# A change to a kernel

A Trainium2 kernel in raw Bass. Each change is traced through the code before it is run; then its result is given, and at the end why.

## The inputs

From the reference program:

~~~python
kernel_name = 'mk_decoder_preln_d1_seqx_r4_f0cea7'
~~~

The reference program's inputs, by name, type and shape:

~~~text
x: float32 [4, 1024, 256]
ctx_768: float32 [4, 77, 192]
L0_attn_W_in: float32 [1088, 256]
L0_attn_dw_weight: float32 [512, 4]
L0_attn_dw_bias: float32 [512]
L0_attn_W_bc: float32 [4096, 512]
L0_attn_W_out: float32 [256, 512]
L0_attn_skip: float32 [512]
L0_attn_A_log: float32 [32, 32]
L0_attn_dt_bias: float32 [32]
L0_xattn_wq: float32 [256, 256]
L0_xattn_bq: float32 [256]
L0_xattn_wk: float32 [192, 256]
L0_xattn_bk: float32 [256]
L0_xattn_wv: float32 [192, 256]
L0_xattn_bv: float32 [256]
L0_xattn_wo: float32 [256, 256]
L0_xattn_bo: float32 [256]
L0_ffn_sW1: float32 [1, 256, 1024]
L0_ffn_sb1: float32 [1, 1024]
L0_ffn_sW2: float32 [1, 1024, 256]
L0_ffn_sb2: float32 [1, 256]
L0_ffn_rW1: float32 [15, 256, 512]
L0_ffn_rb1: float32 [15, 512]
L0_ffn_rW2: float32 [15, 512, 256]
L0_ffn_rb2: float32 [15, 256]
L0_ffn_gW: float32 [256, 15]
L0_ffn_gb: float32 [15]
~~~

## The kernel

This version passes the check below. Parts that the changes do not touch are left out, as marked.

~~~python
from contextlib import ExitStack
import numpy as np
import concourse.bass as bass
# ... lines 4 to 9 stand in the diff
P = 128
B, T, DM = 4, 1024, 256
NTOK = B * T
DI, H, N, DH = 512, 32, 32, 16
KCONV = 4
L = 64
CH = 4
UT = CH * L
NU = NTOK // UT
TT = UT // P
NT = NTOK // P
UPB = T // UT
G, J = 8, 4
# ... lines 23 to 25 left out
class Signal:
    def __init__(self, sem, per):
        self.sem, self.per = sem, per
    def wait(self, eng, u, k):
        eng.wait_ge(self.sem, k if u is None else u * self.per + k)
def constants():
    c = {}
    c["ident"] = np.eye(P, dtype=np.float32)
    jn = np.arange(P) // N
    c["sel4"] = (jn[:, None] == np.arange(J)[None]).astype(np.float32)
    c["blockd"] = (jn[:, None] == (np.arange(J * DH) // DH)[None]).astype(np.float32)
    h = np.arange(64) % H
    c["selh"] = (h[:, None, None] == (np.arange(G)[:, None] * J + jn[None])[None]).astype(np.float32)
    c["causal"] = (np.arange(L)[None] >= (np.arange(P) % L)[:, None]).astype(np.float32)
    r = np.ones((P, 2 * CH * L), np.float32)
    r[:, ::L] = 0
    c["resetm"] = r
    c["contm"] = np.tile((np.arange(NU) % UPB != 0).astype(np.float32)[None], (P, 1))
# ... lines 44 to 49 stand in the diff
PA = PT // P
PBANKS = 5
SV, SW = 16.0, 64.0
PRING = [("xT", 0), ("xT", 1)] + [("val", m) for m in range(4)] + [("par",)]
PRING += [("gate", a) for a in range(PA)] + [("vt", a) for a in range(PA)]
PIDX = {k: i for i, k in enumerate(PRING)}
assert len(PRING) % PBANKS == 0
def projections(nc, d, x, st):
    with ExitStack() as ctx:
        def sb(name, shape, dt=F32):
            return ctx.enter_context(nc.sbuf_tensor("p_" + name, shape, dt))
        def ps(name, shape):
            return ctx.enter_context(nc.psum_tensor("pp_" + name, shape, F32))
        def sem(name):
            return ctx.enter_context(nc.semaphore("p_" + name))
        ident = sb("ident", [P, P])
# ... lines 66 to 71 left out
        mv = sb("mv", [P, NT, 2])
        std = sb("std", [P, NT])
        rstd = sb("rstd", [P, NT])
        xn = sb("xn", [P, 2, PA, DM])
        xnt = sb("xnt", [P, 2, PT])
# ... lines 77 to 86 left out
        w_loaded = sem("w_loaded")
        NW = 4
# ... lines 89 to 93 left out
        xn_ready = Signal(sem("xn_ready"), 1)
# ... lines 95 to 104 left out
        stored = [Signal(sem(f"stored{i}"), 16 * 4) for i in range(2)]
        w_in = sem("w_in")
# ... lines 107 to 120 left out
        block = ctx.enter_context(nc.Block())
        @block.sync
        def _(sp):
            sp.dma_start(xt[:], x.rearrange("(n p) m -> p n m", p=P)).then_inc(x_in, 16)
            for dst, src in ((ident[:], d["ident"]), (win[:], d["W_in"].rearrange("(k p) o -> p k o", p=P)),
                             (convw[:], d["dw_weight"].rearrange("(k p) c -> p k c", p=P)),
                             (convb[:], d["conv_bias"])):
                sp.dma_start(dst, src).then_inc(w_loaded, 16)
            def body(u, par, i):
                raw_ready.wait(sp, u, 1)
                for q in range(2):
                    sp.dma_start(st["raw"][q, bass.ds(i, 1), :, par * PT:(par + 1) * PT].rearrange("a h t -> h (a t)"),
                                 rawp[q * H:(q + 1) * H, :]).then_inc(raw_out.sem, 16)
                sg_ready.wait(sp, u, PA)
                sp.dma_start(st["sg"].rearrange("(u a p) m -> u p a m", a=PA, p=P)[u], sg[:, par]) \
                    .then_inc(stored[par].sem, 16)
                vtok_ready.wait(sp, u, 2 * PA)
                sp.dma_start(st["vtok"].rearrange("(u a p) m -> u p a m", a=PA, p=P)[u], vtok[:, par]) \
                    .then_inc(stored[par].sem, 16)
                vlo_ready.wait(sp, u, 1)
                for v in range(2):
                    sp.dma_start(st["vhl"][2 * u + v], vhl[:, par, :, :, v * UT:(v + 1) * UT]) \
                        .then_inc(stored[par].sem, 16)
            passes(sp, body)
            for s in stored:
                sp.wait_ge(s.sem, 64 * (NPASS // 2) + 64)
            sp.wait_ge(raw_out.sem, 32 * NPASS + 32)
        @block.tensor
        def _(pe):
            pe.wait_ge(w_loaded, 16 * NW)
            def body(u, par, i):
# ... lines 152 to 159 left out
                xn_ready.wait(pe, u, 1)
# ... lines 161 to 192 left out
        def _(act):
# ... lines 194 to 201 left out
            def body(u, par, i):
# ... lines 203 to 227 left out
        def _(pool):
            for i in range(DI // P):
                pool.dma_start(wf[:], wv[i]).then_inc(w_in, 16)
                pool.wait_ge(w_in, 16 * i + 16)
                nc.gpsimd.tensor_scalar(whl[:, 0], wf[:], SW, None, ALU.mult).then_inc(whi_ready, 1)
                pool.wait_ge(whi_ready, 2 * i + 1)
                nc.gpsimd.tensor_scalar(wf[:], wf[:], SW, None, ALU.mult).then_inc(whi_ready, 1)
                pool.wait_ge(whi_ready, 2 * i + 2)
                nc.gpsimd.tensor_tensor(whl[:, 1], wf[:], whl[:, 0], ALU.subtract).then_inc(wlo_ready, 1)
                pool.wait_ge(wlo_ready, i + 1)
                pool.dma_start(wov[i], whl[:]).then_inc(w_out, 16)
                pool.wait_ge(w_out, 16 * i + 16)
        @block.vector
        def _(dve):
# ... lines 242 to 257 left out
            def body(u, par, i):
                dve.sem_clear(step)
                chain = [0]
                def link(ins):
                    chain[0] += 1
                    ins.then_inc(step, 1)
                    dve.wait_ge(step, chain[0])
# ... lines 265 to 289 left out
def parameters(nc, d, st):
    with ExitStack() as ctx:
        def sb(name, shape):
            return ctx.enter_context(nc.sbuf_tensor("q_" + name, shape, F32))
        def sem(name):
            return ctx.enter_context(nc.semaphore("q_" + name))
        NC = T // L
        ident = sb("ident", [P, P])
# ... lines 298 to 300 left out
        ones = sb("ones", [P, T])
# ... lines 302 to 312 left out
        stored = sem("stored")
        step = sem("step")
        block = ctx.enter_context(nc.Block())
        @block.sync
        def _(sp):
            sp.dma_start(ident[:], d["ident"]).then_inc(loaded, 16)
            sp.dma_start(dtb[:], d["dt_bias_b"]).then_inc(loaded, 16)
            for q in range(2):
                sp.dma_start(raw[:, q, :], st["raw"][q].rearrange("b h t -> (b h) t")).then_inc(loaded, 16)
            sp.wait_ge(q_ready, 1)
            for b in range(B):
                r = slice(b * H, (b + 1) * H)
                us = slice(b * UPB, (b + 1) * UPB)
                for q in range(4):
                    sp.dma_start(st["q4"][us, q].rearrange("c h t -> h c t"),
                                 q4[r, q].rearrange("h (c t) -> h c t", c=UPB)).then_inc(stored, 16)
                sp.dma_start(st["qend"][us].rearrange("u h c -> h u c"),
                             qx[r].rearrange("h (u c) -> h u c", u=UPB)).then_inc(stored, 16)
            sp.wait_ge(pts_ready, 6)
            sp.dma_start(st["ptok"].rearrange("(b c) p q a h -> p (b c) (q a h)", b=B),
                         pts[:].rearrange("p b c q a h -> p (b c) (q a h)")).then_inc(stored, 16)
            sp.wait_ge(stored, 16 * (5 * B + 1))
        @block.tensor
        def _(pe):
            pe.wait_ge(loaded, 64)
            pe.wait_ge(q_ready, 1)
            for q in range(3):
                for n in range(8):
                    mm = pe.transpose(tp[:, 2 * q + n // 4, n % 4, :], qd[:, q, n * P:(n + 1) * P], ident[:])
                    if n % 4 == 3:
                        mm.then_inc(t_full, 1)
        @block.scalar
        def _(act):
            act.wait_ge(loaded, 64)
            nc.scalar.activation(raw[:, 0, :], raw[:, 0, :], ACT.Exp, bias=dtb[:, 0:1]).then_inc(act_ready, 1)
            nc.scalar.activation(raw[:, 1, :], raw[:, 1, :], ACT.Tanh, scale=0.5).then_inc(act_ready, 1)
            for q in range(3):
                for half in range(2):
                    act.wait_ge(t_full, 2 * q + half + 1)
                    for a in range(TT):
                        ins = nc.scalar.copy(
                            pts[:, :, 2 * half:2 * half + 2, q, a, :],
                            tp[:, 2 * q + half, a::TT, :].rearrange("p c (b h) -> p b c h", b=B))
                    ins.then_inc(pts_ready, 1)
        @block.vector
        def _(dve):
            V = nc.vector
            chain = [0]
            def link(ins):
                chain[0] += 1
                ins.then_inc(step, 1)
                dve.wait_ge(step, chain[0])
# ... lines 365 to 405 left out
def mixer(nc, d, st, x, x1):
    with ExitStack() as ctx:
        def sb(name, shape, dt=F32):
            return ctx.enter_context(nc.sbuf_tensor(name, shape, dt))
        def ps(name, shape):
            return ctx.enter_context(nc.psum_tensor(name, shape, F32))
        def sem(name):
            return ctx.enter_context(nc.semaphore(name))
        ident = sb("ident", [P, P])
# ... lines 415 to 472 left out
        yp_bank = ps("yp", [P, 512])
        ssp = ssp_bank[:, 0:G * TT * 2 * J].rearrange("p (g a v j) -> p g a v j", g=G, a=TT, v=2)
        yp = yp_bank[:, 0:TT * J * DH].rearrange("p (a e) -> p a e", a=TT)
        kp = ps("kp", [P, 4, 512])
        w_loaded = sem("w_loaded")
        NW = 12
# ... lines 479 to 506 left out
        h_ready = Signal(sem("h_ready"), 4 * CH + 1)
# ... lines 508 to 532 left out
        block = ctx.enter_context(nc.Block())
# ... lines 534 to 593 left out
        def _(pe):
# ... lines 595 to 733 left out
        def _(act):
# ... lines 735 to 738 left out
            def coefs(o, g):
                for q in range(2):
                    src = o[:, q * UT:(q + 1) * UT].rearrange("p (c t) -> p c t", c=CH)
                    dst = coef[:, :, q, g * CH:(g + 1) * CH].rearrange("p t c -> p c t")
# ... lines 743 to 749 left out
            with act.Fori(0, NU) as u:
# ... lines 751 to 767 left out
                for s in range(G + 2):
# ... lines 769 to 774 left out
                    if s >= 2:
# ... lines 776 to 779 left out
                        for odd in range(2):
                            o = take(("G", g, odd))
                            for j in range(J):
                                r = slice(N * j, N * j + N)
                                src = o[r, 0:TT * 2 * J * DH].rearrange("p (a v e) -> p a v e", a=TT, v=2)
# ... lines 785 to 812 left out
        def _(pool):
# ... lines 814 to 864 left out
        def _(dve):
            chain = [0]
            def link(ins):
                chain[0] += 1
                ins.then_inc(step, 1)
                dve.wait_ge(step, chain[0])
# ... lines 871 to 881 left out
            with dve.Fori(0, NU) as u:
# ... lines 883 to 913 left out
                def input_side(g):
# ... lines 915 to 920 left out
                    V.tensor_tensor(bt[:, g, 1, :], m2[:, 0, :], m1[:, 0, :], ALU.subtract).then_inc(bt_ready.sem, 1)
                    bt_ready.wait(dve, u, g + 1)
                for s in range(G + 1):
# ... lines 924 to 933 left out
                    if s % 2 == 1:
# ... lines 935 to 937 left out
                        V.tensor_tensor_scan(pi, resetm[:], pi, 0.0, ALU.mult, ALU.add).then_inc(scan_ready.sem, 1)
# ... lines 939 to 954 left out
                def output_side(g):
# ... lines 956 to 964 left out
                    V.tensor_tensor(ct[:, g % 3], ct[:, g % 3], m2[:], ALU.add).then_inc(ct_ready.sem, 1)
                    ct_ready.wait(dve, u, g + 1)
                def mask(g):
                    k_ready.wait(dve, u, g + 1)
                    if g == 0:
                        h_ready.wait(dve, u, h_ready.per)
# ... lines 971 to 992 left out
                o_ready.wait(dve, u, TT)
                V.tensor_tensor(x1s[:], kp[:, 0:TT, 0:DM], x1s[:], ALU.add).then_inc(x1_ready.sem, 1)
def attention(nc, d, x, x1):
    st = {k: nc.dram_tensor(k + "_scratch", shape, dt).ap() for k, shape, dt in (
        ("raw", (2, B, H, T), F32), ("sg", (NTOK, DI), F32), ("vtok", (NTOK, DI), F32),
        ("vhl", (NU, P, 2, 4, UT), F16), ("whl", (P, 2, 4, H * 4 * N), F16),
        ("q4", (NU, 4, H, UT), F32), ("qend", (NU, H, CH), F32), ("ptok", (NU, P, 3, TT, H), F32))}
    projections(nc, d, x, st)
    parameters(nc, d, st)
    mixer(nc, d, st, x, x1)
# ... lines 1003 to 1009 stand in the diff
    for s in range(XT + 3):
        if 1 <= s <= XT:
            tiles.append(("O", s - 1))
        if 2 <= s <= XT + 1:
            tiles.append(("oT", s - 2))
        if s >= 3:
            tiles.append(("out", s - 3))
    return tiles
XRING = cross_ring()
XIDX = {k: i for i, k in enumerate(XRING)}
assert len(XRING) % 2 == 0
def cross_attention(nc, d, x1, xres):
    with ExitStack() as ctx:
        def sb(name, shape):
            return ctx.enter_context(nc.sbuf_tensor("x_" + name, shape, F32))
        def ps(name, shape):
            return ctx.enter_context(nc.psum_tensor("xp_" + name, shape, F32))
        def sem(name):
            return ctx.enter_context(nc.semaphore("x_" + name))
        ident = sb("ident", [P, P])
        parity = sb("parity", [P, 2])
        ones = sb("ones", [1, P])
# ... lines 1032 to 1048 left out
        mv = sb("mv", [P, XT, 2])
        std = sb("std", [P, XT])
        rstd = sb("rstd", [P, XT])
        xn = sb("xn", [P, XT, DM])
        xnt = sb("xnt", [P, 2, T])
        qt = sb("qt", [P, 2, T])
        mx = sb("mx", [P, 2, 4, 4])
# ... lines 1056 to 1063 left out
        w_loaded = sem("w_loaded")
        NW = 13
        eps_ready = sem("eps_ready")
# ... lines 1067 to 1072 left out
        rstd_ready = Signal(sem("rstd_ready"), 1)
        xn_ready = Signal(sem("xn_ready"), XT)
# ... lines 1075 to 1095 left out
        block = ctx.enter_context(nc.Block())
        @block.sync
        def _(sp):
            for dst, src in (
                    (ident[:], d["ident"]), (parity[:], d["parity"]), (ones[:], d["onesrow"]),
                    (wq[:], d["wq"].rearrange("(k p) o -> p k o", p=P)),
                    (wo[:], d["wo"].rearrange("(k p) o -> p k o", p=P)),
                    (wka[:], d["wk"][0:P]), (wkb[:], d["wk"][P:DC]), (wva[:], d["wv"][0:P]), (wvb[:], d["wv"][P:DC]),
                    (bq[:], d["bq"]), (bk[:], d["bk"]), (bv[:], d["bv"]), (bo[:], d["bo"])):
                sp.dma_start(dst, src).then_inc(w_loaded, 16)
            sp.sem_inc(kv_taken.sem, 1)
            with sp.Fori(0, B) as b:
                kv_taken.wait(sp, b, 1)
                sp.dma_start(xres[:, bass.ds(b * XT, XT), :], x1v[:, bass.ds(b * XT, XT), :]).then_inc(x_in.sem, 16)
                sp.dma_start(ca[:], d["ctxT"][bass.ds(b, 1), 0:P].rearrange("a p s -> p (a s)")).then_inc(c_in.sem, 16)
                sp.dma_start(cb[:], d["ctxT"][bass.ds(b, 1), P:DC].rearrange("a p s -> p (a s)")) \
                    .then_inc(c_in.sem, 16)
        @block.tensor
        def _(pe):
            pe.wait_ge(w_loaded, 16 * NW)
            pe.wait_ge(eps_ready, 2)
            with pe.Fori(0, B) as b:
# ... lines 1118 to 1133 left out
                pe.matmul(o[0:SK, 0:DM], ones[:, 0:SK], bv[:], start=False, stop=True).then_inc(ring_full.sem, 1)
# ... lines 1135 to 1153 left out
                for s in range(XT + 3):
# ... lines 1155 to 1189 left out
                    if s >= 3:
# ... lines 1191 to 1195 left out
                        pe.matmul(o[:, 0:DM], ones[:], bo[:], start=False, stop=True).then_inc(ring_full.sem, 1)
                x2_ready.wait(pe, b, XT)
        @block.scalar
        def _(act):
            act.wait_ge(w_loaded, 16 * NW)
            act.wait_ge(eps_ready, 2)
            with act.Fori(0, B) as b:
# ... lines 1203 to 1207 left out
                for m in range(2):
                    nc.scalar.activation(kraw[:, m, :], o[:, m * SK:(m + 1) * SK], ACT.Identity,
                                         bias=bk[:, m:m + 1]).then_inc(kraw_ready.sem, 1)
# ... lines 1211 to 1214 left out
                nc.scalar.activation(std[:], mv[:, :, 1], ACT.Sqrt, bias=epsln[:, 0:1]).then_inc(std_ready.sem, 1)
# ... lines 1216 to 1224 left out
                for s in range(XT + 2):
                    if 1 <= s <= XT:
                        i = s - 1
                        for q in range(4):
# ... lines 1229 to 1231 left out
                            nc.scalar.activation(pt[:, i % 2, 4 * q:4 * q + 4, :],
                                                 ptp[0:SK, q % 2, :].rearrange("p (h t) -> p h t", h=4),
                                                 ACT.Exp, scale=DQ ** -0.5).then_inc(pt_ready.sem, 1)
# ... lines 1235 to 1240 left out
        def _(dve):
            V = nc.vector
            V.memset(epsln[:], EPS_LN).then_inc(eps_ready, 1)
            V.memset(va[:], 1.0).then_inc(eps_ready, 1)
            dve.wait_ge(w_loaded, 16 * NW)
            with dve.Fori(0, B) as b:
# ... lines 1247 to 1256 left out
                V.reciprocal(rstd[:], std[:]).then_inc(rstd_ready.sem, 1)
                rstd_ready.wait(dve, b, 1)
                for i in range(XT):
                    V.tensor_scalar(xn[:, i, :], xres[:, bass.ds(b * XT + i, 1), :].rearrange("p a m -> p (a m)"),
                                    mv[:, i, 0:1], rstd[:, i:i + 1], ALU.subtract, ALU.mult).then_inc(xn_ready.sem, 1)
# ... lines 1262 to 1265 left out
                for s in range(XT + 3):
                    if s < XT:
                        s_full.wait(dve, b, s + 1)
                        sc = sp_[:, :, 0:4 * SK].rearrange("p r (q k) -> p r q k", q=4)
                        V.tensor_reduce(mx[:, s % 2], sc, AX.X, ALU.max).then_inc(mx_ready.sem, 1)
# ... lines 1271 to 1274 left out
                    if 1 <= s <= XT:
# ... lines 1276 to 1278 left out
                        V.reciprocal(rec[:], o[:, :, DQ]).then_inc(rec_ready.sem, 1)
                        rec_ready.wait(dve, b, i + 1)
                        V.tensor_tensor(osb[:, i % 2].rearrange("p (h e) -> p h e", h=16), o[:, :, 0:DQ],
                                        rec[:].unsqueeze(2).broadcast_to([P, 16, DQ]), ALU.mult) \
                            .then_inc(o_ready.sem, 1)
                    if s >= 3:
                        i = s - 3
                        ring_full.wait(dve, b, XIDX[("out", i)] + 1)
                        xr = xres[:, bass.ds(b * XT + i, 1), :].rearrange("p a m -> p (a m)")
                        V.tensor_tensor(xr, ring[:, XIDX[("out", i)] % 2, 0:DM], xr, ALU.add).then_inc(x2_ready.sem, 1)
        @block.gpsimd
        def _(pool):
# ... lines 1291 to 1345 stand in the diff
        b2_full = sem("b2_full")
        w_in = [sem(f"w_in{i}") for i in range(2)]
        h_full = sem("h_full")
# ... lines 1349 to 1360 stand in the diff
            def load(e, par):
                sp.dma_start(w1[:, par], d["W1"][bass.ds(e, 1)].rearrange("a (k p) f -> p (a k) f", p=P)) \
                    .then_inc(w_in[par], 16)
# ... lines 1364 to 1385 stand in the diff
            for i in range(NT):
                pe.wait_ge(xn_ready, i + 1)
# ... lines 1388 to 1394 stand in the diff
                if i >= 2:
                    pe.wait_ge(lg_ready, i - 1)
                o = yp[:, i % 2, 0:NE]
# ... lines 1398 to 1409 stand in the diff
                        pe.wait_ge(acc_ready, i - 2)
# ... lines 1411 to 1440 stand in the diff
            nc.scalar.activation(std[:], mv[:, :, 1], ACT.Sqrt, bias=epsln[:, 0:1]).then_inc(std_ready, 1)
            act.wait_ge(w_loaded, 16 * NW)
            for i in range(NT):
                act.wait_ge(xt_full, i + 1)
                nc.scalar.copy(xnt[:, :, i * P:(i + 1) * P], hp[:, i % 2, 0:2 * P].rearrange("p (k t) -> p k t", k=2)) \
                    .then_inc(xnt_ready, 1)
# ... lines 1447 to 1475 stand in the diff
            chain = [0]
            def link(ins):
# ... lines 1478 to 1485 stand in the diff
            link(ins)
            for i in range(NT):
                ins = V.bn_aggr(mv[:, i, :], bst[:, i, :])
            ins.then_inc(mv_ready, 1)
# ... lines 1490 to 1534 stand in the diff
    if stage > 1:
        with nc.sbuf_tensor("xres", [P, NT, DM], F32) as xres:
            cross_attention(nc, d, x1, xres)
            experts(nc, d, xres, out)
def layouts(inputs):
    r = {"x": inputs["x"]}
    w = np.asarray(inputs["L0_attn_W_in"])
    order = np.concatenate([np.arange(2 * DI), 2 * DI + 2 * np.arange(H), 2 * DI + 2 * np.arange(H) + 1])
    r["W_in"] = w[order].T
    w = np.asarray(inputs["L0_attn_W_bc"]).reshape(G, J, 4, N, DI)
# ... lines 1545 to 1554 left out
    for k in ("wq", "wk"):
        r[k] = inputs["L0_xattn_" + k]
    r["wv"] = np.asarray(inputs["L0_xattn_wv"])[:, cols]
    r["bv"] = np.asarray(inputs["L0_xattn_bv"])[cols][None]
    r["wo"] = np.asarray(inputs["L0_xattn_wo"])[cols]
    r["bo"] = np.asarray(inputs["L0_xattn_bo"])[None]
    for k in ("bq", "bk"):
        r[k] = np.asarray(inputs["L0_xattn_" + k]).reshape(2, P).T
    ffn = {k[7:]: np.asarray(v) for k, v in inputs.items() if k.startswith("L0_ffn_")}
    r["gW"], r["gb"] = ffn["gW"], ffn["gb"][None]
# ... lines 1565 to 1572 stand in the diff
    import numpy as _np
    import concourse.bacc as _bacc
    from concourse import mybir as _mybir
    from concourse.bass_utils import run_bass_kernel_spmd as _run
    nc = _bacc.Bacc("TRN2", target_bir_lowering=False, num_devices=1)
    arrays, args = {}, {}
    for name, a in layouts(inputs).items():
        arrays[f"in_{name}_dram"] = a
        args[name] = nc.dram_tensor(f"in_{name}_dram", a.shape, _mybir.dt.from_np(a.dtype), kind="ExternalInput").ap()
    out = nc.dram_tensor("out_0_dram", (B, T, DM), F32, kind="ExternalOutput").ap()
# ... lines 1583 to 1585 left out
~~~

## The check

Each version is built for the chip and then run in the instruction-level simulator with its race detector on. The run must end, and the outputs must be finite and agree with the reference within bounds. A version can fail by a data race, a semaphore race, a deadlock, NaN or inf, wrong values, a read of memory that it has not written, or a refusal by the build. The simulator fills memory that was never written with NaN and refuses most reads of bytes that still belong to an earlier tile.

## Change 1, to the kernel above

~~~diff
--- before.py
+++ after.py
@@ -4,6 +4,7 @@
 from concourse import mybir
 F32 = mybir.dt.float32
 F16 = mybir.dt.float16
+I32 = mybir.dt.int32
 ALU = mybir.AluOpType
 ACT = mybir.ActivationFunctionType
 AX = mybir.AxisListType
@@ -44,6 +45,10 @@
     par = (np.arange(P) // 16) % 2
     c["parity"] = np.stack([par == 0, par == 1], 1).astype(np.float32)
     c["onesrow"] = np.ones((1, P), np.float32)
+    c["allones"] = np.ones((P, P), np.float32)
+    c["before"] = (np.arange(P)[:, None] < np.arange(P)[None]).astype(np.float32)
+    c["thr"] = np.tile(np.arange(NTOK // RT, dtype=np.float32)[None] * RT, (P, 1))
+    c["tids"] = np.arange(NRT + 2, dtype=np.float32)[None]
     return c
 PT = 512
 NPASS = NTOK // PT
@@ -1003,7 +1008,6 @@
 SK, DC = 77, 192
 DQ = DM // 16
 XT = T // P
-NE, NX, FF = 15, 17, 512
 def cross_ring():
     tiles = [("kT",), ("v",)] + [("xT", i) for i in range(XT // 2)]
     tiles += [("qT", m, i) for m in range(2) for i in range(T // 512)]
@@ -1291,55 +1295,90 @@
             with pool.Fori(0, B) as b:
                 ring_full.wait(pool, b, 2)
                 pool.sem_inc(kv_taken.sem, 1)
+NE, TOPK, FF = 15, 3, 512
+RT = 256
+NRT = (TOPK * NTOK + NE * (RT - 1)) // RT
+NROW = (NRT + 2) * RT
+XP = 24
 def experts(nc, d, xres, out):
     with ExitStack() as ctx:
-        def sb(name, shape):
-            return ctx.enter_context(nc.sbuf_tensor("f_" + name, shape, F32))
+        def sb(name, shape, dt=F32):
+            return ctx.enter_context(nc.sbuf_tensor("f_" + name, shape, dt))
         def ps(name, shape):
             return ctx.enter_context(nc.psum_tensor("fp_" + name, shape, F32))
         def sem(name):
             return ctx.enter_context(nc.semaphore("f_" + name))
+        xg = nc.dram_tensor("xg_scratch", (NROW, DM), F32).ap()
+        yg = nc.dram_tensor("yg_scratch", (NRT * RT, DM), F32).ap()
         NB = NTOK // 512
         ident = sb("ident", [P, P])
         ones = sb("ones", [1, P])
+        before = sb("before", [P, P])
+        allones = sb("allones", [P, P])
+        thr = sb("thr", [P, NTOK // RT])
+        tids = sb("tids", [1, NRT + 2])
         gw = sb("gw", [P, 2, NE])
         gb = sb("gb", [1, NE])
         b1 = sb("b1", [P, 2, 4])
-        b2 = sb("b2", [NX, DM])
+        b2 = sb("b2", [NE + 1, DM])
         w1 = sb("w1", [P, 2, 2, FF])
         w2 = sb("w2", [P, 2, 4, DM])
         epsln = sb("epsln", [P, 1])
+        zeros = sb("zeros", [P, NROW * DM // P // 8])
         bst = sb("bst", [P, NT, 6])
         mv = sb("mv", [P, NT, 2])
         std = sb("std", [P, NT])
         rstd = sb("rstd", [P, NT])
-        xn = sb("xn", [P, 2, DM])
+        xn = sb("xn", [P, NT, DM])
         xnt = sb("xnt", [P, 2, NTOK])
         lg = sb("lg", [P, NT, NE])
-        nmx = sb("nmx", [P, NT])
+        mx = sb("mx", [P, NT])
         sm = sb("sm", [P, NT])
-        pr = sb("pr", [P, 2, 24])
-        top = sb("top", [P, 8])
-        rest = sb("rest", [P, 24])
-        gate = sb("gate", [P, NT, NX])
-        gt = sb("gt", [NX, 2, P])
+        pr = sb("pr", [P, NT, XP])
+        top = sb("top", [P, NT, 8])
+        rest = sb("rest", [P, NT, XP])
+        mask = sb("mask", [P, NT, NE])
+        gate = sb("gate", [P, NT, NE + 1])
+        gt = sb("gt", [NE + 1, 2, P])
+        off = sb("off", [P, NT + 1, NE])
+        cmp_ = sb("cmp", [P, NE, NTOK // RT])
+        incl = sb("incl", [P, NE + 1])
+        ntl = sb("ntl", [P, NE])
+        first = sb("first", [P, NE])
+        sv = sb("sv", [P, NT, NE])
+        s8 = sb("s8", [P, NT, 8])
+        rowid = sb("rowid", [P, NT, TOPK], I32)
+        eq = sb("eq", [P, NT, NE])
+        gk = sb("gk", [P, TOPK, NT])
+        tcmp = sb("tcmp", [1, NRT + 2, NE])
+        tef = sb("tef", [1, NRT + 2])
+        te = sb("te", [1, NRT + 2], I32)
         hT = sb("hT", [P, 2, 4, 512])
+        xr = sb("xr", [P, 2, 2, DM])
+        xrt = sb("xrt", [P, 2, 2, RT])
+        yr = sb("yr", [P, 2, 2, DM])
         hp = ps("h", [P, 4, 512])
         yp = ps("y", [P, 4, 512])
         w_loaded = sem("w_loaded")
+        NW = 9
         mv_ready = sem("mv_ready")
         std_ready = sem("std_ready")
-        rstd_ready = sem("rstd_ready")
-        eps_ready = sem("eps_ready")
+        zeros_ready = sem("zeros_ready")
+        zeroed = sem("zeroed")
         xn_ready = sem("xn_ready")
         xt_full = sem("xt_full")
         xnt_ready = sem("xnt_ready")
         lg_full = sem("lg_full")
         lg_ready = sem("lg_ready")
+        cent_ready = sem("cent_ready")
         prob_ready = sem("prob_ready")
         step = sem("step")
-        nmx_ready = sem("nmx_ready")
         gate_ready = sem("gate_ready")
+        cum_full = sem("cum_full")
+        cum_used = sem("cum_used")
+        te_ready = sem("te_ready")
+        rowid_ready = sem("rowid_ready")
+        scattered = sem("scattered")
         gt_full = sem("gt_full")
         gt_ready = sem("gt_ready")
         acc_ready = sem("acc_ready")
@@ -1349,12 +1388,26 @@
         h_ready = sem("h_ready")
         y_full = sem("y_full")
         y_used = sem("y_used")
+        xr_in = [sem(f"xr_in{i}") for i in range(2)]
+        xrt_full = sem("xrt_full")
+        xrt_ready = sem("xrt_ready")
+        hr_full = sem("hr_full")
+        hr_ready = sem("hr_ready")
+        yr_full = sem("yr_full")
+        yr_ready = sem("yr_ready")
+        yr_out = [sem(f"yr_out{i}") for i in range(2)]
+        gathered = [sem(f"gathered{c}") for c in range(8)]
+        combined = sem("combined")
         stored = sem("stored")
-        NW = 5
+        outv = out.rearrange("(n p) m -> p n m", p=P)
+        xgv = xg.rearrange("(t a p) m -> t p a m", a=2, p=P)
+        ygv = yg.rearrange("(t a p) m -> t p a m", a=2, p=P)
+        zv = xg.rearrange("(q p a) m -> q p (a m)", q=8, p=P)
         block = ctx.enter_context(nc.Block())
         @block.sync
         def _(sp):
-            for dst, src in ((ident[:], d["ident"]), (ones[:], d["onesrow"]),
+            for dst, src in ((ident[:], d["ident"]), (ones[:], d["onesrow"]), (before[:], d["before"]),
+                             (allones[:], d["allones"]), (thr[:], d["thr"]), (tids[:], d["tids"]),
                              (gw[:], d["gW"].rearrange("(k p) e -> p k e", p=P)), (gb[:], d["gb"]),
                              (b2[:], d["b2"])):
                 sp.dma_start(dst, src).then_inc(w_loaded, 16)
@@ -1364,22 +1417,49 @@
                 sp.dma_start(w2[:, par], d["W2"][bass.ds(e, 1)].rearrange("a (k p) f -> p (a k) f", p=P)) \
                     .then_inc(w_in[par], 16)
                 sp.dma_start(b1[:, par], d["b1"][bass.ds(e, 1)].rearrange("a p f -> p (a f)")).then_inc(w_in[par], 16)
-            load(0, 0)
-            load(1, 1)
-            with sp.Fori(0, 7) as i:
+            load(NE, 0)
+            load(NE + 1, 1)
+            sp.wait_ge(zeros_ready, 1)
+            for q in range(8):
+                sp.dma_start(zv[q], zeros[:]).then_inc(zeroed, 16)
+            def load_routed(t, par):
+                load(sp.value_load(te[0:1, bass.ds(t, 1)], min_val=0, max_val=NE - 1), par)
+                sp.dma_start(xr[:, par], xgv[t]).then_inc(xr_in[par], 16)
+            sp.wait_ge(te_ready, 1)
+            sp.wait_ge(scattered, 16 * NT * TOPK)
+            for par in range(2):
+                sp.wait_ge(y_full, (par + 1) * 2 * NB + 4)
+                load_routed(par, par)
+            with sp.Fori(0, NRT // 2) as i:
                 for par in range(2):
-                    sp.wait_ge(y_full, (2 * i + par + 1) * (2 * NB) + 4)
-                    load(2 * i + par + 2, par)
-            sp.wait_ge(y_full, 15 * 2 * NB + 4)
-            load(16, 0)
-            sp.wait_ge(y_used, NX * 2 * NB + 4)
-            sp.dma_start(out.rearrange("(n p) m -> p n m", p=P), xres[:]).then_inc(stored, 16)
-            sp.wait_ge(stored, 16)
-        def all_experts(eng, body):
-            with eng.Fori(0, 8) as i:
-                for par in range(2):
-                    body(2 * i + par, par, i)
-            body(16, 0, 8)
+                    t = 2 * i + par
+                    sp.wait_ge(yr_full, t + 3)
+                    load_routed(t + 2, par)
+                    sp.wait_ge(yr_ready, t + 3)
+                    sp.dma_start(ygv[t], yr[:, par]).then_inc(yr_out[par], 16)
+            for c in range(8):
+                sp.wait_ge(combined, NT * (TOPK - 1) + 4 * c + 4)
+                sp.dma_start(outv[:, 4 * c:4 * c + 4, :], xres[:, 4 * c:4 * c + 4, :]).then_inc(stored, 16)
+            sp.wait_ge(stored, 16 * 8)
+        @block.gpsimd
+        def _(pool):
+            pool.wait_ge(zeroed, 16 * 8)
+            pool.wait_ge(xn_ready, NT)
+            pool.wait_ge(rowid_ready, 1)
+            for n in range(NT):
+                for k in range(TOPK):
+                    pool.indirect_dma_start(xg, bass.IndirectOffsetOnAxis(ap=rowid[:, n, k:k + 1], axis=0),
+                                            xn[:, n, :], None).then_inc(scattered, 16)
+            pool.wait_ge(scattered, 16 * NT * TOPK)
+            for par in range(2):
+                pool.wait_ge(yr_out[par], 16 * (NRT // 2) + 16)
+            for k in range(TOPK):
+                for n in range(NT):
+                    if k > 0:
+                        pool.wait_ge(combined, (k - 1) * NT + n + 1)
+                    pool.indirect_dma_start(xn[:, n, :], None, yg,
+                                            bass.IndirectOffsetOnAxis(ap=rowid[:, n, k:k + 1], axis=0)) \
+                        .then_inc(gathered[n // 4], 16)
         @block.tensor
         def _(pe):
             pe.wait_ge(w_loaded, 16 * NW)
@@ -1388,7 +1468,7 @@
                 if i >= 2:
                     pe.wait_ge(xnt_ready, i - 1)
                 for k in range(2):
-                    mm = pe.transpose(hp[:, i % 2, k * P:(k + 1) * P], xn[:, i % 2, k * P:(k + 1) * P], ident[:])
+                    mm = pe.transpose(hp[:, i % 2, k * P:(k + 1) * P], xn[:, i, k * P:(k + 1) * P], ident[:])
                 mm.then_inc(xt_full, 1)
             for i in range(NT):
                 pe.wait_ge(xnt_ready, i + 1)
@@ -1398,12 +1478,16 @@
                 for k in range(2):
                     pe.matmul(o, xnt[:, k, i * P:(i + 1) * P], gw[:, k, :], start=(k == 0), stop=False)
                 pe.matmul(o, ones[:], gb[:], start=False, stop=True).then_inc(lg_full, 1)
+            pe.wait_ge(gate_ready, 1)
+            pe.wait_ge(lg_ready, NT)
+            flat = mask[:].rearrange("p n e -> p (n e)")
+            pe.matmul(yp[:, 0, 0:NT * NE], before[:], flat, start=True, stop=True)
+            pe.matmul(yp[:, 1, 0:NT * NE], allones[:], flat, start=True, stop=True).then_inc(cum_full, 1)
             for i in range(NT + 1):
                 if i < NT:
-                    pe.wait_ge(gate_ready, i + 1)
                     if i >= 2:
                         pe.wait_ge(gt_ready, i - 1)
-                    pe.transpose(hp[0:NX, i % 2, 0:P], gate[:, i, :], ident[:]).then_inc(gt_full, 1)
+                    pe.transpose(hp[0:NE + 1, i % 2, 0:P], gate[:, i, :], ident[:]).then_inc(gt_full, 1)
                 if i >= 1:
                     pe.wait_ge(gt_ready, i)
                     if i >= 3:
@@ -1411,30 +1495,59 @@
                     pe.matmul(yp[:, 2 + (i - 1) % 2, 0:DM], gt[:, (i - 1) % 2, :], b2[:], start=True, stop=True) \
                         .then_inc(b2_full, 1)
             pe.wait_ge(acc_ready, NT)
+            pe.wait_ge(cum_used, 1)
             pe.sem_inc(y_full, 4)
-            def expert(e, par, k_e):
-                pe.wait_ge(w_in[par], 48 * k_e + 48)
-                for nb in range(NB + 1):
-                    if nb < NB:
+            for e in range(2):
+                pe.wait_ge(w_in[e], 48)
+                with pe.Fori(0, NB // 2) as ib:
+                    for q in range(2):
+                        nb = 2 * ib + q
                         for f in range(4):
-                            pe.wait_ge(h_ready, (e * NB + nb) * 4 + f + 1)
+                            pe.wait_ge(h_ready, nb * 4 + (e * NB * 4 + f + 1))
                             for k in range(2):
-                                mm = pe.matmul(hp[:, f, :], w1[:, par, k, f * P:(f + 1) * P],
-                                               xnt[:, k, nb * 512:(nb + 1) * 512], start=(k == 0), stop=(k == 1))
+                                mm = pe.matmul(hp[:, f, :], w1[:, e, k, f * P:(f + 1) * P],
+                                               xnt[:, k, bass.ds(nb * 512, 512)], start=(k == 0), stop=(k == 1))
                             mm.then_inc(h_full, 1)
-                    if nb >= 1:
-                        q = nb - 1
-                        pe.wait_ge(h_ready, (e * NB + q) * 4 + 8)
+                        pe.wait_ge(h_ready, nb * 4 + (e * NB * 4 + 8))
                         for a in range(4):
                             if a % 2 == 0:
-                                pe.wait_ge(y_used, (e * NB + q) * 2 + a // 2 + 1)
+                                pe.wait_ge(y_used, nb * 2 + (e * NB * 2 + a // 2 + 1))
                             for f in range(4):
-                                mm = pe.matmul(yp[:, 2 * (q % 2) + a // 2, (a % 2) * DM:(a % 2 + 1) * DM],
-                                               hT[:, q % 2, f, a * P:(a + 1) * P], w2[:, par, f, :],
+                                mm = pe.matmul(yp[:, 2 * q + a // 2, (a % 2) * DM:(a % 2 + 1) * DM],
+                                               hT[:, q, f, a * P:(a + 1) * P], w2[:, e, f, :],
                                                start=(f == 0), stop=(f == 3))
                             if a % 2 == 1:
                                 mm.then_inc(y_full, 1)
-            all_experts(pe, expert)
+            pe.wait_ge(h_ready, 2 * NB * 4 + 4)
+            pe.wait_ge(y_used, 2 * NB * 2 + 4)
+            pe.sem_inc(yr_full, 2)
+            def turn(par):
+                for k in range(2):
+                    for a in range(2):
+                        mm = pe.transpose(yp[:, 2 + par, k * RT + a * P:k * RT + (a + 1) * P],
+                                          xr[:, par, a, k * P:(k + 1) * P], ident[:])
+                mm.then_inc(xrt_full, 1)
+            pe.wait_ge(xr_in[0], 16)
+            turn(0)
+            with pe.Fori(0, NRT // 2) as i:
+                for par in range(2):
+                    t = 2 * i + par
+                    pe.wait_ge(xrt_ready, t + 1)
+                    pe.wait_ge(w_in[par], i * 48 + 96)
+                    for f in range(4):
+                        pe.wait_ge(hr_ready, t * 4 + f + 1)
+                        for k in range(2):
+                            mm = pe.matmul(hp[:, f, 0:RT], w1[:, par, k, f * P:(f + 1) * P], xrt[:, par, k, :], start=(k == 0), stop=(k == 1))
+                        mm.then_inc(hr_full, 1)
+                    pe.wait_ge(xr_in[1 - par], i * 16 + (par * 16 + 16))
+                    turn(1 - par)
+                    pe.wait_ge(yr_ready, t + 1)
+                    pe.wait_ge(hr_ready, t * 4 + 8)
+                    for a in range(2):
+                        for f in range(4):
+                            mm = pe.matmul(yp[:, par, a * DM:(a + 1) * DM], hT[:, par, f, a * P:(a + 1) * P],
+                                           w2[:, par, f, :], start=(f == 0), stop=(f == 3))
+                    mm.then_inc(yr_full, 1)
         @block.scalar
         def _(act):
             act.wait_ge(mv_ready, 1)
@@ -1447,29 +1560,40 @@
             for i in range(NT):
                 act.wait_ge(lg_full, i + 1)
                 nc.scalar.copy(lg[:, i, :], yp[:, i % 2, 0:NE]).then_inc(lg_ready, 1)
-            act.wait_ge(nmx_ready, 1)
-            def gates_out(i):
+            act.wait_ge(cent_ready, 1)
+            nc.scalar.activation(lg[:], lg[:], ACT.Exp).then_inc(prob_ready, 1)
+            for i in range(NT):
                 act.wait_ge(gt_full, i + 1)
                 if i >= 2:
                     act.wait_ge(b2_full, i - 1)
-                nc.scalar.copy(gt[:, i % 2, :], hp[0:NX, i % 2, 0:P]).then_inc(gt_ready, 1)
-            for i in range(NT):
-                if i >= 2:
-                    act.wait_ge(gate_ready, i - 1)
-                nc.scalar.activation(pr[:, i % 2, 0:NE], lg[:, i, :], ACT.Exp, bias=nmx[:, i:i + 1],
-                                     accum_out=sm[:, i:i + 1]).then_inc(prob_ready, 1)
-                if i >= 1:
-                    gates_out(i - 1)
-            gates_out(NT - 1)
+                nc.scalar.copy(gt[:, i % 2, :], hp[0:NE + 1, i % 2, 0:P]).then_inc(gt_ready, 1)
             act.sem_inc(h_ready, 4)
-            def expert(e, par, k_e):
-                for nb in range(NB):
-                    act.wait_ge(y_full, (e * NB + nb) * 2 + 2)
+            act.sem_inc(hr_ready, 4)
+            for e in range(2):
+                with act.Fori(0, NB // 2) as ib:
+                    for q in range(2):
+                        nb = 2 * ib + q
+                        act.wait_ge(y_full, nb * 2 + (e * NB * 2 + 2))
+                        for f in range(4):
+                            act.wait_ge(h_full, nb * 4 + (e * NB * 4 + f + 1))
+                            nc.scalar.activation(hT[:, q, f, :], hp[:, f, :], ACT.Gelu,
+                                                 bias=b1[:, e, f:f + 1]).then_inc(h_ready, 1)
+            act.wait_ge(y_full, 2 * NB * 2 + 4)
+            def turned(par):
+                nc.scalar.copy(xrt[:, par], yp[:, 2 + par, :].rearrange("p (k t) -> p k t", k=2)) \
+                    .then_inc(xrt_ready, 1)
+            act.wait_ge(xrt_full, 1)
+            turned(0)
+            with act.Fori(0, NRT // 2) as i:
+                for par in range(2):
+                    t = 2 * i + par
+                    act.wait_ge(yr_full, t + 1)
                     for f in range(4):
-                        act.wait_ge(h_full, (e * NB + nb) * 4 + f + 1)
-                        nc.scalar.activation(hT[:, nb % 2, f, :], hp[:, f, :], ACT.Gelu,
-                                             bias=b1[:, par, f:f + 1]).then_inc(h_ready, 1)
-            all_experts(act, expert)
+                        act.wait_ge(hr_full, t * 4 + f + 1)
+                        nc.scalar.activation(hT[:, par, f, 0:RT], hp[:, f, 0:RT], ACT.Gelu,
+                                             bias=b1[:, par, f:f + 1]).then_inc(hr_ready, 1)
+                    act.wait_ge(xrt_full, t + 2)
+                    turned(1 - par)
         @block.vector
         def _(dve):
             V = nc.vector
@@ -1478,8 +1602,11 @@
                 chain[0] += 1
                 ins.then_inc(step, 1)
                 dve.wait_ge(step, chain[0])
+            V.memset(zeros[:], 0.0).then_inc(zeros_ready, 1)
             V.memset(pr[:], -1.0)
             V.memset(gate[:], 1.0)
+            V.memset(off[:], 0.0)
+            V.memset(incl[:], 0.0)
             link(V.memset(epsln[:], EPS_LN))
             for i in range(NT):
                 ins = V.bn_stats(bst[:, i, :], xres[:, i, :])
@@ -1490,45 +1617,91 @@
             dve.wait_ge(std_ready, 1)
             link(V.reciprocal(rstd[:], std[:]))
             for i in range(NT):
-                if i >= 2:
-                    dve.wait_ge(xt_full, i - 1)
-                V.tensor_scalar(xn[:, i % 2, :], xres[:, i, :], mv[:, i, 0:1], rstd[:, i:i + 1],
+                V.tensor_scalar(xn[:, i, :], xres[:, i, :], mv[:, i, 0:1], rstd[:, i:i + 1],
                                 ALU.subtract, ALU.mult).then_inc(xn_ready, 1)
-                dve.wait_ge(xn_ready, i + 1)
-                ins = V.tensor_tensor(xres[:, i, :], xres[:, i, :], xn[:, i % 2, :], ALU.add)
+            dve.wait_ge(xn_ready, NT)
+            for i in range(0, NT, 4):
+                ins = V.tensor_tensor(xres[:, i:i + 4, :], xres[:, i:i + 4, :], xn[:, i:i + 4, :], ALU.add)
             link(ins)
+            dve.wait_ge(w_loaded, 16 * NW)
             dve.wait_ge(lg_ready, NT)
-            link(V.tensor_reduce(nmx[:], lg[:], AX.X, ALU.max))
-            V.tensor_scalar(nmx[:], nmx[:], -1.0, None, ALU.mult).then_inc(nmx_ready, 1)
-            for i in range(NT + 1):
-                if i < NT:
-                    dve.wait_ge(prob_ready, i + 1)
-                    link(V.reciprocal(sm[:, i:i + 1], sm[:, i:i + 1]))
-                    link(V.tensor_scalar(pr[:, i % 2, 0:NE], pr[:, i % 2, 0:NE], sm[:, i:i + 1], None, ALU.mult))
-                    link(V.max(top[:], pr[:, i % 2, :]))
-                    link(V.memset(top[:, 3:8], -1.0))
-                    link(V.match_replace(rest[:], top[:], pr[:, i % 2, :], 0.0))
-                    V.tensor_tensor(gate[:, i, 0:NE], pr[:, i % 2, 0:NE], rest[:, 0:NE], ALU.subtract) \
-                        .then_inc(gate_ready, 1)
-                if i >= 1:
-                    dve.wait_ge(b2_full, i)
-                    V.tensor_tensor(xres[:, i - 1, :], yp[:, 2 + (i - 1) % 2, 0:DM], xres[:, i - 1, :], ALU.add) \
-                        .then_inc(acc_ready, 1)
-            dve.wait_ge(gate_ready, NT)
+            def per(v, k):
+                return v.unsqueeze(2).broadcast_to([P, v.shape[1], k])
+            def each(v, k):
+                return v.unsqueeze(1).broadcast_to([v.shape[0], k, v.shape[1]])
+            link(V.tensor_reduce(mx[:], lg[:], AX.X, ALU.max))
+            V.tensor_tensor(lg[:], lg[:], per(mx[:], NE), ALU.subtract).then_inc(cent_ready, 1)
+            dve.wait_ge(prob_ready, 1)
+            link(V.tensor_reduce(sm[:], lg[:], AX.X, ALU.add))
+            link(V.reciprocal(sm[:], sm[:]))
+            link(V.tensor_tensor(pr[:, :, 0:NE], lg[:], per(sm[:], NE), ALU.mult))
+            for i in range(NT):
+                ins = V.max(top[:, i, :], pr[:, i, :])
+            link(ins)
+            link(V.memset(top[:, :, TOPK:8], -1.0))
+            for i in range(NT):
+                ins = V.match_replace(rest[:, i, :], top[:, i, :], pr[:, i, :], -1.0)
+            link(ins)
+            link(V.tensor_scalar(mask[:], rest[:, :, 0:NE], 0.0, None, ALU.is_lt))
+            V.tensor_tensor(gate[:, :, 0:NE], pr[:, :, 0:NE], mask[:], ALU.mult).then_inc(gate_ready, 1)
+            dve.wait_ge(cum_full, 1)
+            cum = yp[:, 0, 0:NT * NE].rearrange("p (n e) -> p n e", n=NT)
+            tot = yp[:, 1, 0:NT * NE].rearrange("p (n e) -> p n e", n=NT)
+            for n in range(NT):
+                link(V.tensor_tensor(off[:, n + 1, :], tot[:, n, :], off[:, n, :], ALU.add))
+            link(V.tensor_tensor(cmp_[:], per(off[:, NT, :], NTOK // RT), each(thr[:], NE), ALU.is_gt))
+            link(V.tensor_reduce(ntl[:], cmp_[:], AX.X, ALU.add))
+            for e in range(NE):
+                link(V.tensor_tensor(incl[:, e + 1:e + 2], incl[:, e:e + 1], ntl[:, e:e + 1], ALU.add))
+            link(V.tensor_tensor(tcmp[:], tids[:].unsqueeze(2).broadcast_to([1, NRT + 2, NE]),
+                                 each(incl[0:1, 1:], NRT + 2), ALU.is_ge))
+            link(V.tensor_reduce(tef[:], tcmp[:], AX.X, ALU.add))
+            V.tensor_scalar(te[:], tef[:], NE - 1.0, None, ALU.min).then_inc(te_ready, 1)
+            link(V.tensor_scalar(first[:], incl[:, 0:NE], float(RT), 1.0, ALU.mult, ALU.add))
+            V.tensor_tensor(sv[:], cum, off[:, 0:NT, :], ALU.add).then_inc(cum_used, 1)
+            dve.wait_ge(cum_used, 1)
+            link(V.tensor_tensor(sv[:], sv[:], each(first[:], NT), ALU.add))
+            link(V.tensor_tensor(sv[:], sv[:], mask[:], ALU.mult))
+            for n in range(NT):
+                ins = V.max(s8[:, n, :], sv[:, n, :])
+            link(ins)
+            V.tensor_scalar(rowid[:], s8[:, :, 0:TOPK], 1.0, None, ALU.subtract).then_inc(rowid_ready, 1)
+            for k in range(TOPK):
+                link(V.tensor_tensor(eq[:], sv[:], per(s8[:, :, k], NE), ALU.is_equal))
+                link(V.tensor_tensor(eq[:], eq[:], gate[:, :, 0:NE], ALU.mult))
+                link(V.tensor_reduce(gk[:, k, :], eq[:], AX.X, ALU.add))
+            for i in range(NT):
+                dve.wait_ge(b2_full, i + 1)
+                V.tensor_tensor(xres[:, i, :], yp[:, 2 + i % 2, 0:DM], xres[:, i, :], ALU.add).then_inc(acc_ready, 1)
+            dve.wait_ge(acc_ready, NT)
             dve.sem_inc(y_used, 4)
-            def expert(e, par, k_e):
-                for nb in range(NB):
-                    for half in range(2):
-                        n2 = (e * NB + nb) * 2 + half
-                        dve.wait_ge(y_full, n2 + 5)
-                        dve.wait_ge(y_used, n2 + 1)
-                        for a in range(2):
-                            i = nb * 4 + half * 2 + a
-                            ins = V.scalar_tensor_tensor(
-                                xres[:, i, :], yp[:, 2 * (nb % 2) + half, a * DM:(a + 1) * DM],
-                                gate[:, i, bass.ds(e, 1)], xres[:, i, :], ALU.mult, ALU.add)
-                        ins.then_inc(y_used, 1)
-            all_experts(dve, expert)
+            for e in range(2):
+                with dve.Fori(0, NB // 2) as ib:
+                    for q in range(2):
+                        nb = 2 * ib + q
+                        for half in range(2):
+                            dve.wait_ge(y_full, nb * 2 + (e * NB * 2 + half + 5))
+                            dve.wait_ge(y_used, nb * 2 + (e * NB * 2 + half + 1))
+                            xr2 = xres[:, bass.ds(nb * 4 + half * 2, 2), :]
+                            V.tensor_tensor(xr2, yp[:, 2 * q + half, :].rearrange("p (a m) -> p a m", a=2),
+                                            xr2, ALU.add).then_inc(y_used, 1)
+            for s in yr_out:
+                dve.sem_inc(s, 16)
+            dve.sem_inc(yr_ready, 2)
+            with dve.Fori(0, NRT // 2) as i:
+                for par in range(2):
+                    t = 2 * i + par
+                    dve.wait_ge(yr_full, t + 3)
+                    dve.wait_ge(yr_out[par], i * 16 + 16)
+                    V.tensor_copy(yr[:, par], yp[:, par, :].rearrange("p (a m) -> p a m", a=2)).then_inc(yr_ready, 1)
+            dve.wait_ge(y_used, 2 * NB * 2 + 4)
+            for k in range(TOPK):
+                for n in range(NT):
+                    dve.wait_ge(gathered[n // 4], 64 * k + 64)
+                    if k > 0:
+                        dve.wait_ge(combined, (k - 1) * NT + n + 1)
+                    V.scalar_tensor_tensor(xres[:, n, :], xn[:, n, :], gk[:, k, n:n + 1], xres[:, n, :],
+                                           ALU.mult, ALU.add).then_inc(combined, 1)
 def program(nc, d, out, stage=3):
     x1 = nc.dram_tensor("x1_scratch", (NTOK, DM), F32).ap() if stage > 1 else out
     attention(nc, d, d["x"].rearrange("b t m -> (b t) m"), x1)
@@ -1565,8 +1738,8 @@
     sw1 = ffn["sW1"][0].reshape(DM, 2, FF).transpose(1, 0, 2)
     r["W1"] = np.concatenate([ffn["rW1"], sw1])
     r["W2"] = np.concatenate([ffn["rW2"], ffn["sW2"][0].reshape(2, FF, DM)])
-    r["b1"] = np.concatenate([ffn["rb1"], ffn["sb1"][0].reshape(2, FF)]).reshape(NX, 4, P).transpose(0, 2, 1)
-    r["b2"] = np.concatenate([ffn["rb2"], ffn["sb2"], np.zeros((1, DM), np.float32)])
+    r["b1"] = np.concatenate([ffn["rb1"], ffn["sb1"][0].reshape(2, FF)]).reshape(NE + 2, 4, P).transpose(0, 2, 1)
+    r["b2"] = np.concatenate([ffn["rb2"], ffn["sb2"]])
     r.update(constants())
     return {k: np.ascontiguousarray(v) for k, v in r.items()}
 def kernel(**inputs):
~~~

### Trace

1. The hunks, in order.
- `I32` is added. `constants()` gains `allones`, `before`, `thr`, `tids`. The old `NE, NX, FF` line goes and new constants stand before `experts`.
- Allocations: DRAM `xg`, `yg`; a 32-slot `xn`; routing buffers; `xr`, `xrt`, `yr`. New semaphores, `NW = 9`.
- sync: zero fill of `xg`, shared loads, `load_routed`, `yr` stores, output in eighths.
- gpsimd: 96 scatters and 96 gathers.
- tensor: counting matmuls into `yp` banks 0 and 1, two shared passes, `turn`, routed loop.
- scalar: one Exp, `gt` copies, Gelu loops, `turned`.
- vector: routing arithmetic, shared accumulation, `yr` copies, combine.
- `layouts`: `b1` with 17 entries, `b2` with 16 rows.

2. Sizes. NTOK = 4096, NT = 32, NB = 8. NRT = (12288 + 15·255)//256 = 62, so 31 double trips. NROW = 64·256 = 16384. One eighth of `xg` is 2048 rows, 16 per partition, 4096 floats, the width of `zeros`. Is 62 tiles enough? The sum of ceil(c/256) is at most floor(16113/256) = 62. Constants use `RT` only when called, after module load. Nine tuples stand in the load list, matching `NW`.

3. Does SBUF hold it? Large items in bytes: `xres`, `xn`, `xnt` 32768 each; `zeros`, `hT` 16384 each; `w1`, `w2` 8192 each; `xr`, `xrt`, `yr` 4096 each. These give 159744. All the small items add about 32.3 KB, so about 192 KB against roughly 208 KiB usable on the Trainium skill's SBUF page. The margin is over 20 KB. PSUM is the same eight banks.

4. Routing values. `mask` is `rest < 0`; `match_replace` puts -1.0 on the three top values and on pad columns, and only columns 0 to 14 are read. `before[k,m] = k<m` as lhsT yields, at output m, the count of earlier partitions. The output is 480 floats, within a bank. `off[n+1] = tot[n] + off[n]` starts from the memset row 0. `thr` runs 0..3840, so the count of `thr < off` is ceil(off/256), including 16 at 4096. `incl` is the running sum from 0. `first = 256*incl + 1`, hence `sv` is row+1 where masked and 0 elsewhere. Values stay below 2^24. `V.max` over 15 columns gives three distinct positive rows per token, and `rowid` subtracts 1. Equality with `sv` picks the expert for `gk`. `te` counts `tids >= incl[e+1]` and clamps to 14, inside `max_val`. Shapes [P,15,16], [1,64,15], [P,32,15] agree.

5. Are vector reads ordered without the link? `V.memset(off[:], 0.0)` has no increment, but the linked `epsln` memset follows on a strict FIFO engine, and many linked operations precede the read. `gate` is written with `gate_ready` and read for `eq` after `cum_full`, which PE raises after waiting on `gate_ready`. `sv` is followed by a wait on `cum_used`. `te` is read only by sync after `te_ready`. Only one PSUM input occurs in each of `tot+off` and `cum+off`.

6. PSUM handover around counting. PE waits `lg_ready` 32 before writing banks 0 and 1. The b2 products use banks 2 and 3. `pe.wait_ge(cum_used, 1)` and `acc_ready` 32 precede the shared passes. Could vector and PE block each other? PE at b2 trip i=3 waits `acc_ready` 1; vector reaches that loop after work needing only `cum_full`, already raised. No cycle.
`act.sem_inc(h_ready, 4)` could fire before the last `gt` copy ends, being a sequencer operation; PE itself has already waited `gt_ready` 32, so the banks are free.

7. Shared passes. With n = 8e+nb, PE waits `h_ready` 4n+f+1 and 4n+8 from a start of 4. For half h, slot n2 = 2n+h waits `y_used` n2+1, meaning slot n2-4 is drained. Vector waits `y_full` n2+5. Act waits 2n+2, meaning the product n-2 finished with `hT[q]`. First trip: 1, 8, 1, 5, 2. Last (n=15): 61..64, 68, 31/32, 35/36, 32. All meet the totals 68 and 36.

8. Loads and `xg`. Shared `load(NE,0)` brings `w_in[0]` to 48. Tile 0's load waits `y_full` 20, expert 0 finished; tile 1's waits 36. PE waits 96+48i: 96 at i=0, 816 at i=15, 1536 at i=30, the 32nd load of that slot. Can two loads in flight on one semaphore mix? Load t+2 waits `yr_full` t+3, so tile t was consumed first. Zero fill completes (128) before the pool scatters; sync reads `xg` after 1536, the full count of 96 scatters. Tiles 62 and 63 hold zeros, so no unwritten byte is read.

9. Routed loop, tile t. `xrt_ready` t+1; hp bank f waits `hr_ready` 4t+f+1, Gelu f of tile t-1. `turn(1-par)` writes bank 3-par, last read by `turned` of tile t-1, covered by `xrt_ready`. It waits `xr_in[1]` 16i+16 or `xr_in[0]` 16i+32; at t=61 this is 512, tile 62's load, issued when tile 60 ended. The product waits `yr_ready` t+1, so copy t-2 is done, and `hr_ready` 4t+8. Act's `yr_full` t+1 frees `hT[par]` of t-2. `xrt[1-par]` is overwritten after all `hr_full` of t-1. Vector waits t+3 and `yr_out[par]` 16i+16; its own increment supplies the first 16. No trip starves.

10. Could `yr_out` be met by different increments? The vector `sem_inc(s, 16)` precedes the first `yr_ready`, which sync needs before its first store, so they are ordered. Pool's 512 equals 31 stores plus 16.

11. Scatters in flight: do they collide in `xg`? Nothing orders them among themselves, but step 4 gives every (token, expert) pair its own row, so the bytes differ. A detector going by the whole tensor would object; the printed lines do not show that. The indices sit one per partition, and the scattered data is one full row.

12. Gathers overwrite `xn`. `scattered` 1536 and both `yr_out` totals come first, so the scatters' reads and PE's transposes have ended. For k>0 gather n waits `combined` (k-1)·32+n+1, the consumer of that slot. `gathered[g]` reaches 64k+64 from four gathers; a gather of round k+1 in that group starts only after a combine that waited on the full count, so no early completion fills it. Stores wait 64+4c+4, up to 96.

13. Tail: the loads of tile 63 and the weights of 62 are never waited on. Their bytes have no later reader or writer here, so no memory hazard follows; whether the end of the kernel objects to unfinished increments is not shown.

14. Forecast: it should pass. The riskiest access is the unordered set of scatters into `xg`, closed by distinct `rowid` values and the total wait on `scattered`. Residual risk lies in the detector's treatment of indirect rows and the unawaited last prefetch.

Verdict before the run: it passes the check (chance of passing: 79 in 100).

### Result

The version passed the check.

## Why change 1 passed

A near version failed with a semaphore race:

~~~text
SemaphoreRace: DVE (I-7930) waits for semaphore $236 f_gathered >= 16, which can be met by Pool (I-5734) (incremented it to 16) and also by Pool (I-5776) (incremented it to 240): on hardware the wait may pass after either.
~~~

From that version to this one:

~~~diff
--- before.py
+++ after.py
@@ -1310,5 +1310,5 @@
             return ctx.enter_context(nc.semaphore("f_" + name))
         xg = nc.dram_tensor("xg_scratch", (NROW, DM), F32).ap()
-        yg = nc.dram_tensor("yg_scratch", (NROW, DM), F32).ap()
+        yg = nc.dram_tensor("yg_scratch", (NRT * RT, DM), F32).ap()
         NB = NTOK // 512
         ident = sb("ident", [P, P])
@@ -1397,5 +1397,5 @@
         yr_ready = sem("yr_ready")
         yr_out = [sem(f"yr_out{i}") for i in range(2)]
-        gathered = sem("gathered")
+        gathered = [sem(f"gathered{c}") for c in range(8)]
         combined = sem("combined")
         stored = sem("stored")
@@ -1460,5 +1460,5 @@
                     pool.indirect_dma_start(xn[:, n, :], None, yg,
                                             bass.IndirectOffsetOnAxis(ap=rowid[:, n, k:k + 1], axis=0)) \
-                        .then_inc(gathered, 16)
+                        .then_inc(gathered[n // 4], 16)
         @block.tensor
         def _(pe):
@@ -1698,5 +1698,5 @@
             for k in range(TOPK):
                 for n in range(NT):
-                    dve.wait_ge(gathered, 16 * (k * NT + n + 1))
+                    dve.wait_ge(gathered[n // 4], 64 * k + 64)
                     if k > 0:
                         dve.wait_ge(combined, (k - 1) * NT + n + 1)
~~~

The place most easily broken is the gather of rows into `xn`. In round 0 Pool issues 32 `indirect_dma_start` gathers with no wait between them, and vector consumes them while others are still in flight.

The near version counted them all on one semaphore and waited `16 * (k * NT + n + 1)`. Its message names that: `f_gathered >= 16` can be met by the gather that made it 16 or by another that made it 240 (15 × 16). The Trainium skill's DMA page gives the rule: one semaphore shared by DMAs in flight can pass a partial count before the intended one has landed.

In this version `gathered[n // 4]` serves four gathers per round, and vector waits `64 * k + 64`, the full sum of 4 × 16 × (k+1). At a group's first wait in a round, no proper subset of the gathers issued by then reaches it; the round's other three waits on that group come after that one. Later rounds cannot fill the count early: the gather of round k waits `combined` at `(k - 1) * NT + n + 1`, and that combine itself followed a full 64k on the group. So all four of the earlier round had landed. The shorter `yg` plays no part in the race. On a chip the near version could combine rows not yet written; not run.

The trace in hindsight. Step 12 decided it: it saw that `gathered[g]` reaches 64k+64 only from four gathers, and that the next round's gather follows a combine that had waited on the full count. Step 14 ranked the scatters into `xg` as riskiest; the waits on them ask only for the total 1536, while the near version's fault lay in the gathers, which step 12 had already closed. The pass settles, for the checker, step 11's doubt about unordered scatters and step 13's about the unawaited last prefetch; neither is settled for the chip.

To carry over. When several DMAs in flight increment one semaphore, check that the first wait on each batch asks for the full sum of all increments that can have been issued by then, except those ordered after the increments it counts, and that the next batch on it starts only after such a wait or after the increments that the wait counts.
